# A change to a kernel

A Trainium2 kernel in Tile for eight cores. Each change is traced through the code before it is run; then its result is given, and at the end why.

## The inputs

From the reference program:

~~~python
kernel_name = 'mk_prb_d1_jaxref_r4_26b9dd'
~~~

The reference program's inputs, by name, type and shape, before any split over the cores:

~~~text
L0_attn_x: bfloat16 [2, 2048, 256]
L0_attn_context: bfloat16 [2, 512, 256]
L0_attn_Wqkvu: bfloat16 [1024, 256]
L0_attn_bqkvu: bfloat16 [1024]
L0_attn_Wout: bfloat16 [256, 256]
L0_attn_bout: bfloat16 [256]
L0_attn_theta: bfloat16 [16, 1, 16]
L0_attn_ln_w: bfloat16 [256]
L0_attn_ln_b: bfloat16 [256]
L0_ffn_W_r: bfloat16 [256, 256]
L0_ffn_W_k: bfloat16 [256, 256]
L0_ffn_W_v: bfloat16 [256, 256]
L0_ffn_mu_r: bfloat16 [256]
L0_ffn_mu_k: bfloat16 [256]
~~~

## The kernel

This version passes the check below.

~~~python
import math
import ml_dtypes
import numpy as np
import concourse.bass as bass
from concourse import mybir
from concourse.libnrt import PhysicalAddress, get_dma_mask_from_physical, logical_to_physical_core_id
F32 = mybir.dt.float32
BF = mybir.dt.bfloat16
AF = mybir.ActivationFunctionType
OP = mybir.AluOpType
ET = mybir.EngineType
CORES = ("core_a", "core_b", "hbm")
NC = 8
EPS = 1e-5
TWO_PI = 6.283185
MAGIC = 12582912.0
def input_shard_spec():
    return {
        "L0_attn_x": (None, CORES, None),
        "L0_attn_Wout": (CORES, None),
        "L0_ffn_W_r": (CORES, None),
        "L0_ffn_W_k": (CORES, None),
        "L0_ffn_W_v": (CORES, None),
    }
def _consts():
    p = np.arange(128)
    c = np.zeros((128, 100), np.float32)
    for core in range(1, NC):
        c[:, core * 8 + core - 1] = 1.0
    c[:, 64:68] = (p[:, None] // 32 == np.arange(4)[None, :])
    c[:, 68:100] = ((p[:, None] // 16) % 2 == (np.arange(32)[None, :] // 16))
    return c
def _turns():
    w = np.arange(2048, dtype=np.float64) / (2.0 * math.pi)
    rows = []
    for _ in range(3):
        piece = w.astype(ml_dtypes.bfloat16)
        rows.append(piece)
        w = w - piece.astype(np.float64)
    return np.stack(rows)
def kernel(tc, ins, outs):
    nc = tc.nc
    nc.scalar.preload_act_table_set("silu_and_others")
    cdram = nc.inline_tensor(_consts(), name="cst_f32")
    pdram = nc.inline_tensor(_turns(), name="turns_bf")
    with tc.sbuf_pool(name="cp", bufs=1) as cp, tc.psum_pool(name="ps", bufs=8) as pp, tc.manual_schedule():
        _body(tc, nc, cp, pp, ins, outs[0], cdram, pdram)
def _body(tc, nc, cp, pp, ins, out, cdram, pdram):
    x = ins["L0_attn_x"]
    bq = ins["L0_attn_bqkvu"]
    def psum(dt=F32):
        return pp.tile([128, 512 if dt == F32 else 1024], dt, name="ps", tag="ps")
    def sb(shape, dt, name):
        return cp.tile(shape, dt, name=name)
    xs = [sb([128, 2, 256], BF, f"x{b}") for b in range(2)]
    wkv = sb([128, 4, 256], BF, "wkv")
    wqu = sb([128, 4, 256], BF, "wqu")
    wb = sb([128, 256], BF, "wb")
    cst = sb([128, 100], F32, "cst")
    turns = sb([3, 2048], BF, "turns")
    theta3 = sb([3, 256], BF, "theta3")
    mur = sb([4, 128], BF, "mur")
    pvr = sb([12, 128], BF, "pvr")
    bkr = sb([1, 256], BF, "bkr")
    bvb = sb([128, 256], BF, "bvb")
    boutb = sb([128, 256], BF, "boutb")
    W = ins["L0_attn_Wqkvu"]
    D = nc.sync.dma_start
    D(out=xs[0][:], in_=x[0].rearrange("(t p) d -> p t d", p=128))
    D(out=theta3[:], in_=ins["L0_attn_theta"][:, :, :].flatten().unsqueeze(0).broadcast_to([3, 256]))
    D(out=turns[:], in_=pdram[:, :])
    D(out=xs[1][:], in_=x[1].rearrange("(t p) d -> p t d", p=128))
    D(out=wkv[:], in_=W[256:768, :].rearrange("(r p) d -> p r d", p=128))
    D(out=boutb[:], in_=ins["L0_attn_bout"][:].unsqueeze(0).broadcast_to([128, 256]))
    D(out=bkr[:], in_=bq[256:512].unsqueeze(0))
    D(out=wb[96:128, :], in_=ins["L0_ffn_W_v"][:, :])
    D(out=bvb[:], in_=bq[512:768].unsqueeze(0).broadcast_to([128, 256]))
    D(out=wqu[:, 0:2, :], in_=W[0:256, :].rearrange("(r p) d -> p r d", p=128))
    D(out=wqu[:, 2:4, :], in_=W[768:1024, :].rearrange("(r p) d -> p r d", p=128))
    for i, n in enumerate(("L0_ffn_mu_r", "L0_ffn_mu_k")):
        D(out=mur[2 * i:2 + 2 * i, :], in_=ins[n][:].rearrange("(c p) -> c p", p=128))
    D(out=cst[:], in_=cdram[:, :])
    D(out=pvr[0:8, :], in_=bq[:].rearrange("(c p) -> c p", p=128))
    for i, n in enumerate(("L0_attn_ln_w", "L0_attn_ln_b")):
        D(out=pvr[8 + 2 * i:10 + 2 * i, :], in_=ins[n][:].rearrange("(c p) -> c p", p=128))
    zed = sb([128, 512], BF, "zed")
    nc.vector.memset(zed[:], 0.0)
    ones = sb([1, 128], BF, "ones")
    nc.vector.memset(ones[:], 1.0)
    mhalf = sb([128, 2], F32, "mhalf")
    nc.vector.memset(mhalf[:], -0.5)
    halfpi = sb([128, 1], F32, "halfpi")
    nc.vector.memset(halfpi[:], math.pi / 2)
    magic = sb([128, 1], F32, "magic")
    nc.vector.memset(magic[:], MAGIC)
    ident = sb([128, 128], BF, "ident")
    def fill(n, cols=512):
        w = psum()
        for _ in range(n):
            nc.tensor.matmul(w[:, 0:cols], zed[:, 0:128], zed[:, 0:cols], start=True, stop=True)
    fill(3)
    pid_pe = nc.tensor.partition_id()
    fill(2)
    mask4 = cst[:, 64:68]
    mask2 = cst[:, 68:100]
    wkvT = sb([128, 2, 4, 128], BF, "wkvT")
    wquT = sb([128, 2, 4, 128], BF, "wquT")
    wtb = sb([128, 8, 2, 4, 32], BF, "wtb")
    sall = [sb([128, 8, 130], BF, f"sall{b}") for b in range(2)]
    pieces = [(0, 0, 0, 64), (0, 0, 64, 64), (0, 1, 0, 128)] + [(1, t, 64 * h, 64) for t in range(2) for h in range(2)]
    ybig = [sb([pc[3], 7, 256], BF, f"ybig{i}") for i, pc in enumerate(pieces)]
    ym = [sb([128, 2, 256], BF, f"ym{b}") for b in range(2)]
    xnT = [sb([128, 2, 258], BF, f"xnT{b}") for b in range(2)]
    WO, RV, KV, WV = 0, 1, 2, 3
    with tc.collective(
        replica_groups=[list(range(NC))],
        shared_outs=[wtb[:], sall[0][:], sall[1][:]] + [y[:] for y in ybig],
        sems=10,
    ) as cc:
        nc.gpsimd.memset(ident[:], 0.0)
        nc.gpsimd.affine_select(out=ident[:], in_=ident[:], compare_op=OP.not_equal, fill=1.0, base=0, pattern=[[-1, 128]], channel_multiplier=1)
        for i, n in enumerate(("L0_attn_Wout", "L0_ffn_W_r", "L0_ffn_W_k")):
            nc.gpsimd.dma_start(out=wb[32 * i:32 * i + 32, :], in_=ins[n][:, :])
        V, A, P, T = nc.vector, nc.scalar, nc.gpsimd, nc.tensor
        yT = sb([128, 512], F32, "yT")
        ns = sb([128, 512], F32, "ns")
        ab = sb([128, 512], F32, "ab")
        tab = sb([128, 2, 2, 256], BF, "tab")
        tabT = sb([128, 2, 2, 256], BF, "tabT")
        pturn = psum()
        for t in range(2):
            T.matmul(pturn[:, 256 * t:256 * t + 256], turns[:, bass.ds(pid_pe * 256 + 128 * t, 128)], theta3[:], start=True, stop=True)
        A.activation(yT[:], pturn[:], AF.Identity, bias=magic[:])
        def w_t(src, rs=range(4)):
            pw = psum(BF)
            for r in rs:
                for c in range(2):
                    T.transpose(pw[:, 512 * c + 128 * r:512 * c + 128 * r + 128], src[:, r, 128 * c:128 * c + 128], ident[:])
            return pw
        mv1 = [sb([128, 2, 2], F32, f"mv{b}") for b in range(2)]
        rs1 = [sb([128, 2], F32, f"rs{b}") for b in range(2)]
        def stats_a(st, src):
            for t in range(2):
                V.bn_stats(st[:, t, :], src[t])
        def stats_b(st, mv, ve, rs, between=None):
            for t in range(2):
                V.bn_aggr(mv[:, t, :], st[:, t, :])
                if between:
                    next(between)
            V.tensor_scalar(ve[:], mv[:, :, 1], EPS, None, OP.add)
            P.tensor_tensor(rs[:], ve[:], mhalf[:], OP.pow)
        st1 = [sb([128, 2, 6], F32, f"st{b}") for b in range(2)]
        ve1 = [sb([128, 2], F32, f"ve{b}") for b in range(2)]
        def ln_stats_a(b):
            stats_a(st1[b], [xs[b][:, t, :] for t in range(2)])
        def ln_stats_b(b):
            stats_b(st1[b], mv1[b], ve1[b], rs1[b])
        xnl = [sb([128, 2, 256], BF, f"xn{b}") for b in range(2)]
        def ln_apply(b):
            for t in range(2):
                V.tensor_scalar(xnl[b][:, t, :], xs[b][:, t, :], mv1[b][:, t, 0:1], rs1[b][:, t:t + 1], OP.subtract, OP.mult)
        def transposes4(dst, src):
            for t in range(2):
                for c in range(2):
                    T.transpose(dst[:, c, 128 * t:128 * t + 128], src(t, c), ident[:])
        def x_t(b):
            pt = psum(BF)
            ptv = pt[:, 0:512].rearrange("p (c n) -> p c n", c=2)
            transposes4(ptv, lambda t, c: xnl[b][:, t, 128 * c:128 * c + 128])
            return ptv
        sk = [sb([128, 2, 256], BF, f"sk{b}") for b in range(2)]
        vt = [sb([128, 2, 256], BF, f"vt{b}") for b in range(2)]
        kp = [sb([128, 2, 2, 256], BF, f"kp{b}") for b in range(2)]
        msgS = [sb([128, 130], BF, f"msgS{b}") for b in range(2)]
        def kv_bias():
            pks = [psum(), psum()]
            for pk in pks:
                T.matmul(pk[:, 0:256], ones[:], bkr[:], start=True, stop=False)
            return pks, psum()
        def kv_mm(b, pk):
            pks, pv_ = pk
            def lhs(t, c):
                return xnT[b][:, c, 2 + 128 * t:130 + 128 * t]
            for t in range(2):
                for c in range(2):
                    T.matmul(pv_[:, 256 * t:256 * t + 256], lhs(t, c), wkvT[:, c, 2:4, :], start=(c == 0), stop=(c == 1))
            for t in range(2):
                for c in range(2):
                    T.matmul(pks[t][:, 0:256], lhs(t, c), wkvT[:, c, 0:2, :], start=False, stop=(c == 1))
        def kv_act(b, t, pk):
            A.activation(sk[b][:, t, :], pk[0][t][:, 0:256], AF.Silu)
        def kv_v(b, pk):
            V.tensor_tensor(vt[b][:], pk[1][:].rearrange("p (t n) -> p t n", t=2), bvb[:].unsqueeze(1).broadcast_to([128, 2, 256]), OP.add)
        def kv_rot(b, t):
            V.tensor_tensor(kp[b][:, :, t, :], sk[b][:, t, :].unsqueeze(1).broadcast_to([128, 2, 256]), tab[:, :, t, :], OP.mult)
        def s_mm(b):
            pS = psum()
            pSv = pS[:, 0:128].rearrange("p (q n) -> p q n", q=4)
            for t in range(2):
                for q in range(4):
                    c, g = q // 2, q % 2
                    for j in range(4):
                        o = 128 * c + 32 * j
                        T.matmul(
                            pSv[32 * j:32 * j + 32, q, :], kp[b][:, g, t, o:o + 32], vt[b][:, t, o:o + 32],
                            start=(t == 0 and q == 0), stop=(t == 1), skip_group_check=True, tile_position=(0, 32 * j),
                        )
            return pSv
        def s_msg(b, pSv):
            V.tensor_tensor(msgS[b][:, 0:128].rearrange("p (q n) -> p q n", q=4), pSv, mask2.unsqueeze(1).broadcast_to([128, 4, 32]), OP.mult)
        def s_send(b):
            cc.remote_dma_broadcast_einops(sall[b][:], msgS[b][:], remote_sem=cc.sems[1 + b], repeat="R p n -> S p R n")
            cc.wait_inc(cc.sems[1 + b], 16, acquire=[sall[b][:]])
        def proj_t(b, r0):
            ps = [psum(), psum()]
            for m in range(2):
                for c in range(2):
                    T.matmul(ps[m][:, 0:256], wquT[:, c, r0 + m, :], xnT[b][:, c, 2:258], start=(c == 0), stop=(c == 1))
            return ps
        qs = [sb([128, 2, 256], BF, f"qs{b}") for b in range(2)]
        qp = [sb([128, 2, 2, 256], BF, f"qp{b}") for b in range(2)]
        ut = [sb([128, 2, 256], BF, f"ut{b}") for b in range(2)]
        wow = sb([128, 2, 256], BF, "wow")
        wob = sb([128, 2, 256], BF, "wob")
        def q_act(b, ps):
            for m in range(2):
                A.activation(qs[b][:, m, :], ps[m][:, 0:256], AF.Silu, bias=pv[:, m:m + 1])
        def u_act(b, ps):
            for m in range(2):
                A.activation(ut[b][:, m, :], ps[m][:, 0:256], AF.Identity, bias=pv[:, 6 + m:7 + m])
        def wout_scale(i, dst, cs=(0, 1)):
            for c in cs:
                P.tensor_scalar(dst[:, c, :].rearrange("p (r n) -> p r n", r=8), wtb[:, :, c, WO, :], pv[:, 8 + 2 * i + c:9 + 2 * i + c], 1.0, OP.mult, OP.mult)
        dx = [sb([128, 2, 256], BF, f"dx{b}") for b in range(2)]
        mx = [[sb([128, 2, 256], BF, f"mx{b}{w}") for w in range(2)] for b in range(2)]
        mix = [[sb([128, 2, 256], BF, f"mix{b}{w}") for w in range(2)] for b in range(2)]
        def shift_diff(eng, b):
            eng.tensor_tensor(dx[b][:, :, 1:256], xnT[b][:, :, 3:258], xnT[b][:, :, 2:257], OP.subtract)
        def shift_mul(eng, b, w, cs=(0, 1)):
            for c in cs:
                if eng is A:
                    eng.activation(mx[b][w][:, c, 1:256], dx[b][:, c, 1:256], AF.Copy, scale=mu[:, w, c:c + 1])
                elif eng is P:
                    eng.tensor_scalar(mx[b][w][:, c, 1:256], dx[b][:, c, 1:256], mu[:, w, c:c + 1], 1.0, OP.mult, OP.mult)
                else:
                    eng.tensor_scalar(mx[b][w][:, c, 1:256], dx[b][:, c, 1:256], mu[:, w, c:c + 1], None, OP.mult)
        def shift_add(eng, b, w):
            eng.tensor_tensor(mix[b][w][:, :, 1:256], mx[b][w][:, :, 1:256], xnT[b][:, :, 2:257], OP.add)
        def boundary(b):
            tmp = sb([128, 2, 8], F32, f"btmp{b}")
            xp = sb([128, 2], F32, f"xp{b}")
            d0 = sb([128, 2], F32, f"d0{b}")
            m0 = sb([128, 2, 2], F32, f"m0{b}")
            V.tensor_tensor(tmp[:], sall[b][:, :, 128:130].rearrange("p r c -> p c r"), prevm[:].unsqueeze(1).broadcast_to([128, 2, 8]), OP.mult)
            yield
            V.tensor_reduce(xp[:], tmp[:], mybir.AxisListType.X, OP.add)
            yield
            V.tensor_tensor(d0[:], xnT[b][:, :, 2], xp[:], OP.subtract)
            yield
            V.tensor_tensor(m0[:], mu[:], d0[:].unsqueeze(1).broadcast_to([128, 2, 2]), OP.mult)
            yield
            for w in (1, 0):
                V.tensor_tensor(mix[b][w][:, :, 0], m0[:, w], xp[:], OP.add)
                yield
        def ffn_r(b):
            pr = psum()
            for t in range(2):
                for c in range(2):
                    T.matmul(pr[:, 256 * t:256 * t + 256], mix[b][0][:, c, 128 * t:128 * t + 128], wtb[:, :, c, RV, :], start=(c == 0), stop=(c == 1))
            return pr
        def ffn_k(b):
            pk = psum()
            for m in range(2):
                for c in range(2):
                    for j in range(4):
                        T.matmul(pk[32 * j:32 * j + 32, 256 * m:256 * m + 256], wtb[:, 4 * m + j, c, KV, :], mix[b][1][:, c, :], start=(c == 0), stop=(c == 1), skip_group_check=True, tile_position=(0, 32 * j))
            return pk
        kr = [sb([128, 512], BF, f"kr{b}") for b in range(2)]
        k2 = [sb([128, 2, 256], BF, f"k2{b}") for b in range(2)]
        rt = [sb([128, 512], BF, f"rt{b}") for b in range(2)]
        f = [sb([128, 512], F32, f"f{b}") for b in range(2)]
        def ffn_v(b):
            pw = psum()
            for t in range(2):
                for c in range(2):
                    T.matmul(pw[:, 256 * t:256 * t + 256], k2[b][:, c, 128 * t:128 * t + 128], wtb[:, :, c, WV, :], start=(c == 0), stop=(c == 1))
            return pw
        def s_sum(b):
            ps = psum()
            for r in range(8):
                T.matmul(ps[:, 0:128], ident[:], sall[b][:, r, 0:128], start=(r == 0), stop=(r == 7))
            return ps
        Dd = [sb([128, 4, 4, 32], BF, f"D{b}") for b in range(2)]
        def expand(b, ps):
            V.tensor_tensor(
                Dd[b][:], ps[:, 0:128].rearrange("p (q n) -> p q n", q=4).unsqueeze(2).broadcast_to([128, 4, 4, 32]),
                mask4.unsqueeze(1).unsqueeze(3).broadcast_to([128, 4, 4, 32]), OP.mult)
        def out_mm(b):
            pos = []
            for t in range(2):
                po = psum()
                for c in range(2):
                    for g in range(2):
                        T.matmul(po[:, 128 * c:128 * c + 128], qp[b][:, g, c, 128 * t:128 * t + 128], Dd[b][:, 2 * c + g].rearrange("p j n -> p (j n)"), start=(g == 0), stop=(g == 1))
                pos.append(po)
            return pos
        mv2 = [sb([128, 2, 2], F32, f"mv2{b}") for b in range(2)]
        rs2 = [sb([128, 2], F32, f"rs2{b}") for b in range(2)]
        on = [sb([128, 2, 256], BF, f"on{b}") for b in range(2)]
        z = [sb([128, 2, 256], BF, f"z{b}") for b in range(2)]
        def out_stats(b, pos, between=None):
            st = sb([128, 2, 6], F32, f"st2{b}")
            stats_a(st, [po[:, 0:256] for po in pos])
            if between:
                next(between)
            stats_b(st, mv2[b], sb([128, 2], F32, f"ve2{b}"), rs2[b], between)
        dg = [sb([128, 2, 128], BF, f"dg{b}") for b in range(2)]
        def out_centre(b, t, pos):
            A.activation(on[b][:, t, :], pos[t][:, 0:256], AF.Identity, scale=-1.0, bias=mv2[b][:, t, 0:1])
        def out_diag(b, t):
            V.tensor_scalar(dg[b][:, t, :], ident[:], rs2[b][:, t:t + 1], -1.0, OP.mult, OP.mult)
        def out_t(b, t):
            pt = psum()
            for c in range(2):
                T.matmul(pt[:, 128 * c:128 * c + 128], on[b][:, t, 128 * c:128 * c + 128], dg[b][:, t, :], start=True, stop=True, skip_group_check=True)
            return pt
        def out_gate(b, t, pt):
            V.tensor_tensor(z[b][:, :, 128 * t:128 * t + 128], pt[:, 0:256].rearrange("p (c n) -> p c n", c=2), ut[b][:, :, 128 * t:128 * t + 128], OP.mult)
        xb = [sb([128, 2, 256], BF, f"xb{b}") for b in range(2)]
        def x_bias(b):
            P.tensor_tensor(xb[b][:], xs[b][:], boutb[:].unsqueeze(1).broadcast_to([128, 2, 256]), OP.add)
        def residual_x(b, ts):
            pz = psum()
            sl = slice(256 * ts[0], 256 * ts[-1] + 256)
            T.matmul(pz[:, sl], ident[:], xb[b][:].rearrange("p t n -> p (t n)")[:, sl], start=True, stop=False, skip_group_check=True)
            return pz
        def residual_u(b, ts, pz):
            for t in ts:
                for c in range(2):
                    T.matmul(pz[:, 256 * t:256 * t + 256], ut[b][:, c, 128 * t:128 * t + 128], wob[:, c, :], start=False, stop=False, skip_group_check=True)
        def out_proj(b, t, pz):
            for c in range(2):
                T.matmul(pz[:, 256 * t:256 * t + 256], z[b][:, c, 128 * t:128 * t + 128], wow[:, c, :], start=False, stop=(c == 1), skip_group_check=True)
        def result(b, t, pz):
            V.tensor_tensor(ym[b][:, t, :], pz[:, 256 * t:256 * t + 256], f[b][:, 256 * t:256 * t + 256], OP.add)
        def square(b):
            A.activation(k2[b][:].rearrange("p c n -> p (c n)"), kr[b][:], AF.Square)
        def ffn_f(b, pw, t):
            sl = slice(256 * t, 256 * t + 256)
            V.scalar_tensor_tensor(f[b][:, sl], rt[b][:, sl], 1.0, pw[:, sl], OP.add, OP.mult)
        def send():
            for arm in tc.SwitchCoreId([ET.Pool, ET.SP], n=512):
                r = arm.logical % 8
                first = arm.logical - r
                phys = [logical_to_physical_core_id(first + k, arm.node_id_4, trn_type="TRN2") for k in range(8)]
                pa = PhysicalAddress.from_phys(phys[0])
                masks = [get_dma_mask_from_physical(p, phys[0]) for p in phys]
                total = sum(bin(m).count("1") for m in masks[1:])
                if r:
                    for i, (b, t, p0, n) in enumerate(pieces):
                        cc.remote_dma(ybig[i][:, r - 1, :], ym[b][p0:p0 + n, t, :], remote_sem=cc.sems[3 + i], pid=pa.pnc, routing_id=pa.rid, dma_engine_mask=masks[r])
                else:
                    rows = [out[b].rearrange("(r t p) d -> t p r d", p=128, t=2) for b in range(2)]
                    for i, (b, t, p0, n) in enumerate(pieces):
                        if i in (2, 3):
                            nc.sync.dma_start(out=out[b, 0:256].rearrange("(t p) d -> p t d", p=128), in_=ym[b][:])
                        cc.wait_inc(cc.sems[3 + i], total, acquire=[ybig[i][:]])
                        nc.sync.dma_start(out=rows[b][t, p0:p0 + n, 1:8], in_=ybig[i][:])
        pv = sb([128, 12], F32, "pv")
        mu = sb([128, 2, 2], F32, "mu")
        msgB = sb([128, 2, 4, 32], BF, "msgB")
        prevm = sb([128, 8], F32, "prevm")
        def xn1(t):
            V.tensor_scalar(xnl[1][:, t, :], xs[1][:, t, :], mv1[1][:, t, 0:1], rs1[1][:, t:t + 1], OP.subtract, OP.mult)
        ln_stats_a(0)
        ln_stats_b(0)
        ln_stats_a(1)
        pid_pool = P.partition_id()
        x_bias(0)
        fill(2)
        pwv = w_t(wkv, (2, 3))
        pwk = w_t(wkv, (0, 1))
        ln_apply(0)
        V.scalar_tensor_tensor(ns[:], yT[:], MAGIC, pturn[:], OP.subtract, OP.subtract)
        def wkv_half(copy, r, p):
            copy(wkvT[:, :, r:r + 2, :], p[:].rearrange("p (c r n) -> p c r n", c=2, r=4)[:, :, r:r + 2, :])
        wkv_half(A.copy, 2, pwv)
        wkv_half(A.copy, 0, pwk)
        ptx = x_t(0)
        pB = psum(BF)
        for c in range(2):
            T.transpose(pB[:, 128 * c:128 * c + 128], wb[:, 128 * c:128 * c + 128], ident[:])
        pBv = pB[:, 0:256].rearrange("p (c w n) -> p c w n", c=2, w=4)
        pkb = kv_bias()
        V.bn_aggr(mv1[1][:, 0, :], st1[1][:, 0, :])
        V.tensor_copy(xnT[0][:, :, 2:258], ptx)
        V.bn_aggr(mv1[1][:, 1, :], st1[1][:, 1, :])
        V.tensor_scalar(ab[:].bitcast(mybir.dt.uint32), ns[:].bitcast(mybir.dt.uint32), 0x7FFFFFFF, None, OP.bitwise_and)
        V.tensor_scalar(ve1[1][:], mv1[1][:, :, 1], EPS, None, OP.add)
        P.tensor_tensor(rs1[1][:], ve1[1][:], mhalf[:], OP.pow)
        V.tensor_copy(msgB[:], pBv)
        cc.remote_dma_broadcast_einops(wtb[:], msgB[:], remote_sem=cc.sems[0], repeat="R p c w n -> S p R c w n")
        cc.wait_inc(cc.sems[0], 16, acquire=[wtb[:]])
        shift_diff(P, 0)
        A.activation(tab[:, 1].rearrange("p t n -> p (t n)"), ns[:], AF.Sin, scale=-TWO_PI)
        kv_mm(0, pkb)
        A.activation(tab[:, 0].rearrange("p t n -> p (t n)"), ab[:], AF.Sin, scale=-TWO_PI, bias=halfpi[:])
        kv_act(0, 0, pkb)
        kv_act(0, 1, pkb)
        P.tensor_copy(prevm[:], cst[:, bass.ds(pid_pool * 8, 8)])
        x_bias(1)
        pw2 = w_t(wqu)
        pt2 = psum(BF)
        for g in (1, 0):
            ptv = pt2[:, 512 * g:512 * g + 512].rearrange("p (c n) -> p c n", c=2)
            transposes4(ptv, lambda t, c: tab[:, g, t, 128 * c:128 * c + 128])
        pM = psum(BF)
        T.transpose(pM[:, 0:4], mur[:, :], ident[0:4, 0:4])
        A.copy(msgS[0][:, 128:130], xnT[0][:, :, 257])
        kv_v(0, pkb)
        xn1(0)
        kv_rot(0, 0)
        kv_rot(0, 1)
        A.copy(wquT[:].rearrange("p c r n -> p (c r n)"), pw2[:])
        pS = s_mm(0)
        xn1(1)
        V.tensor_copy(mu[:], pM[:, 0:4].rearrange("p (w c) -> p w c", w=2))
        s_msg(0, pS)
        s_send(0)
        shift_mul(P, 0, 1)
        shift_add(P, 0, 1)
        ptx = x_t(1)
        A.copy(tabT[:].rearrange("p g c n -> p (g c n)"), pt2[:])
        pkb = kv_bias()
        V.tensor_copy(xnT[1][:, :, 2:258], ptx)
        kv_mm(1, pkb)
        shift_diff(V, 1)
        pP = psum(BF)
        T.transpose(pP[:, 0:12], pvr[:, :], ident[0:12, 0:12])
        pq = proj_t(0, 0)
        A.copy(msgS[1][:, 128:130], xnT[1][:, :, 257])
        kv_act(1, 0, pkb)
        kv_act(1, 1, pkb)
        A.copy(pv[:], pP[:, 0:12])
        q_act(0, pq)
        bd0 = boundary(0)
        shift_mul(V, 1, 1)
        kv_v(1, pkb)
        kv_rot(1, 0)
        next(bd0)
        kv_rot(1, 1)
        next(bd0)
        wout_scale(1, wob, (0,))
        def q_rot(eng, b, g, cs=slice(0, 2)):
            eng.tensor_tensor(qp[b][:, g, cs], qs[b][:, cs], tabT[:, g, cs], OP.mult)
        q_rot(P, 0, 0, slice(0, 1))
        psum0 = s_sum(0)
        pS = s_mm(1)
        next(bd0)
        expand(0, psum0)
        pu = proj_t(0, 2)
        s_msg(1, pS)
        s_send(1)
        shift_mul(P, 0, 0)
        shift_add(P, 1, 1)
        wout_scale(1, wob, (1,))
        u_act(0, pu)
        q_rot(V, 0, 1)
        q_rot(V, 0, 0, slice(1, 2))
        next(bd0)
        next(bd0)
        next(bd0)
        pq = proj_t(1, 0)
        pos = out_mm(0)
        q_act(1, pq)
        pkf = ffn_k(0)
        pu1 = proj_t(1, 2)
        bd1 = boundary(1)
        st2 = [sb([128, 2, 6], F32, f"st2{b}") for b in range(2)]
        ve2 = [sb([128, 2], F32, f"ve2{b}") for b in range(2)]
        def bns(b, t, pos):
            V.bn_stats(st2[b][:, t, :], pos[t][:, 0:256])
        def aggr(b, t):
            V.bn_aggr(mv2[b][:, t, :], st2[b][:, t, :])
        def rstd(b):
            V.tensor_scalar(ve2[b][:], mv2[b][:, :, 1], EPS, None, OP.add)
            P.tensor_tensor(rs2[b][:], ve2[b][:], mhalf[:], OP.pow)
        bns(0, 0, pos)
        bns(0, 1, pos)
        aggr(0, 0)
        shift_add(V, 0, 0)
        aggr(0, 1)
        q_rot(V, 1, 0)
        rstd(0)
        wout_scale(0, wow, (0, 1))
        shift_mul(A, 1, 0)
        A.activation(kr[0][:], pkf[:], AF.Relu, scale=math.sqrt(0.5))
        out_centre(0, 0, pos)
        out_centre(0, 1, pos)
        q_rot(V, 1, 1)
        psum1 = s_sum(1)
        next(bd1)
        expand(1, psum1)
        out_diag(0, 0)
        out_diag(0, 1)
        next(bd1)
        square(0)
        next(bd1)
        pr = ffn_r(0)
        shift_add(P, 1, 0)
        u_act(1, pu1)
        A.activation(rt[0][:], pr[:], AF.Tanh, scale=0.5)
        pz = [residual_x(0, (0,)), residual_x(0, (1,))]
        pos1 = out_mm(1)
        pt0 = out_t(0, 0)
        pt1 = out_t(0, 1)
        pw = ffn_v(0)
        residual_u(0, (0,), pz[0])
        bns(1, 0, pos1)
        out_gate(0, 0, pt0)
        next(bd1)
        bns(1, 1, pos1)
        next(bd1)
        ffn_f(0, pw, 0)
        aggr(1, 0)
        aggr(1, 1)
        next(bd1)
        out_centre(1, 0, pos1)
        out_centre(1, 1, pos1)
        rstd(1)
        out_proj(0, 0, pz[0])
        residual_u(0, (1,), pz[1])
        pkf = ffn_k(1)
        result(0, 0, pz[0])
        out_gate(0, 1, pt1)
        out_proj(0, 1, pz[1])
        pr = ffn_r(1)
        A.activation(kr[1][:], pkf[:], AF.Relu, scale=math.sqrt(0.5))
        square(1)
        A.activation(rt[1][:], pr[:], AF.Tanh, scale=0.5)
        ffn_f(0, pw, 1)
        out_diag(1, 0)
        out_diag(1, 1)
        result(0, 1, pz[1])
        pz0 = residual_x(1, (0,))
        pz1 = residual_x(1, (1,))
        pt0 = out_t(1, 0)
        pt1 = out_t(1, 1)
        pw = ffn_v(1)
        residual_u(1, (0,), pz0)
        out_gate(1, 0, pt0)
        out_gate(1, 1, pt1)
        ffn_f(1, pw, 0)
        out_proj(1, 0, pz0)
        residual_u(1, (1,), pz1)
        out_proj(1, 1, pz1)
        result(1, 0, pz0)
        ffn_f(1, pw, 1)
        result(1, 1, pz1)
        send()
~~~

## The check

Each version is built for the chip and then run in the instruction-level simulator with its race detector on. The run must end, and the outputs must be finite and agree with the reference within bounds. A version can fail by a data race, a semaphore race, a deadlock, NaN or inf, wrong values, a read of memory that it has not written, or a refusal by the build. The simulator fills memory that was never written with NaN and refuses most reads of bytes that still belong to an earlier tile. Tile gives a tile its slot at its first write; tiles of one tag take their slots in the order in which the code first writes them, while other ready work may be reordered; a deadlock over slots is found when the kernel is built.

## Change 1, to the kernel above

~~~diff
--- before.py
+++ after.py
@@ -272,8 +272,7 @@
             pk = psum()
             for m in range(2):
                 for c in range(2):
-                    for j in range(4):
-                        T.matmul(pk[32 * j:32 * j + 32, 256 * m:256 * m + 256], wtb[:, 4 * m + j, c, KV, :], mix[b][1][:, c, :], start=(c == 0), stop=(c == 1), skip_group_check=True, tile_position=(0, 32 * j))
+                    T.matmul(pk[:, 256 * m:256 * m + 256], wtb[:, 4 * m:4 * m + 4, c, KV, :], mix[b][1][:, c, :], start=(c == 0), stop=(c == 1), skip_group_check=True)
             return pk
         kr = [sb([128, 512], BF, f"kr{b}") for b in range(2)]
         k2 = [sb([128, 2, 256], BF, f"k2{b}") for b in range(2)]
~~~

### Trace

1. The diff has one hunk, in `ffn_k`. The four-way loop over `j` goes, and each (m, c) now issues one matmul. Its stationary operand is `wtb[:, 4 * m:4 * m + 4, c, KV, :]`, its output is `pk[:, 256 * m:256 * m + 256]`, and `tile_position` is gone. It touches the PSUM tile `pk` (tag `ps`), reads `wtb` and `mix[b][1]`, and adds no semaphore, tag or tile.

2. Shapes. `wtb` is [128, 8, 2, 4, 32] in bf16, so along a partition r steps 256 elements, c 128, w 32 and n 1. The new stationary operand is [128, 4, 32] with steps 256 and 1 from offset 1024m + 128c + 64 (KV = 2). That gives K = 128 and 128 columns. The moving operand `mix[b][1][:, c, :]` is [128, 256] and the output is [128, 256] fp32. 128 columns is the array width, and 256 fp32 is 1024 bytes, half a 2 KiB bank.

3. Does each column reach the same partition as before? Column 32j + n of the new operand is `wtb[:, 4m+j, c, KV, n]`. The old matmul j put column n on partition 32j + n. For m=0: j=0, n=0 gives rank 0 on partition 0; j=1, n=5 gives rank 1 on partition 37; j=3, n=31 gives rank 3 on partition 127. For m=1, j=2, n=0 gives rank 6 on partition 64. Every value keeps its place, so `square` and `ffn_v` read the same layout.

4. Are the reads in bounds? The largest offset is m=1, c=1, j=3, n=31: 1024 + 128 + 64 + 768 + 31 = 2015, below 2048. The slice 4:8 ends at the eighth rank.

5. Do the accumulation flags still work? The order is (m0,c0,start), (m0,c1), (m1,c0,start), (m1,c1,stop). The first start clears the whole bank over four quadrants and overwrites columns 0–255. The second matmul finds those bits set and adds. The start at m=1 clears the bank's bits again, columns 0–255 included, but only bits and not data, and nothing accumulates there later. Columns 256–511 are overwritten, then added to. The sum over c is complete for both halves.

6. Can two TensorE writes collide in the bank? The hazard is between different row tiles. All four matmuls now use the full array with K = 128, and the Trainium skill's TensorE page says matmuls start and complete in program order. The number of writers per bank falls from sixteen to four.

7. Is a stationary operand with two free dimensions legal? This is the one new form: the other stationary operands in the printed code slice to one free run. `wtb[:, :, c, RV, :]` in `ffn_r` has the same strided form, but as the moving operand. The Trainium skill's SBUF page describes an engine operand as one start address with step and count pairs, and reports stationary bf16 reads with a later step working on trn2. A step of 256 fits the 16-bit field, and the partition dimension is untouched. The start offset is a whole number of bf16 elements.

8. Fast weight load now applies, since the count is 128 and the dtype is bf16. The skill lists a column-step range of -1,023 to 1,024; here the inner step is 1 and each 32-column chunk is one rank. How a chunk step is derived from a two-level pattern the skill does not say. That is a code-generation matter, and no printed line makes the builder reject it.

9. Is the default tile position consistent? The operands and the output all start at partition 0 with 128 rows and columns, as in `proj_t`, which passes no `tile_position`. `skip_group_check=True` also appears without a tile position in `out_t`.

10. Are the reads ordered? `wtb` is acquired by `cc.wait_inc(cc.sems[0], 16, acquire=[wtb[:]])`, written earlier than both `ffn_k` calls. Tile tracks the read by access, and the new access covers the union of the four old ones. `mix[b][1]` gets columns 1–255 from `shift_add` and column 0 from `boundary`. For b=0 all six `next(bd0)` precede `ffn_k(0)`. For b=1, six `next(bd1)` precede `ffn_k(1)`, the w=1 column being written at the fifth.

11. Slots: `pk = psum()` stays, with its first write at the same code position, so the order of the eight `ps` slots is unchanged and no new slot cycle arises.

12. Weighing: values, flags, bounds and ordering all close. The riskiest access is the two-level stationary pattern; the operand model of step 7 closes it, leaving a builder refusal as the remaining possibility. The forecast is that the version passes.

Verdict before the run: it passes the check (chance of passing: 80 in 100).

### Result

The version was refused by the build.

~~~text
AssertionError: matmul: the stationary operand (lhsT) lowers to [[2048, 128], [256, 4], [1, 32]], which must be a [K, M] pattern with exactly one free dimension (got 3 dims including the partition dim); slice or rearrange lhsT so its free dims merge (the compiler back end: "RHS AP can only have one free dimension")
~~~

## Trying a fix

The message says that the stationary operand lowers to [[2048, 128], [256, 4], [1, 32]], while only one free dimension is allowed. In `wtb` ([128, 8, 2, 4, 32]) a rank steps 2 * 4 * 32 = 256 elements, but one rank's KV columns fill only 32, so `4 * m:4 * m + 4` cannot merge with the last dimension. The new lhsT line in `ffn_k` set this off; the four-way loop had read one run of 32. No other printed lhsT has two free runs. The repair can supply 128 adjacent columns in rank order. Packing the KV columns once into a tile, read at 128m, does so and keeps the single matmul. Laying `wtb` out anew would touch the broadcast and every other reader.

~~~diff
--- before.py
+++ after.py
@@ -221,4 +221,5 @@
         qp = [sb([128, 2, 2, 256], BF, f"qp{b}") for b in range(2)]
         ut = [sb([128, 2, 256], BF, f"ut{b}") for b in range(2)]
+        wkf = sb([128, 2, 256], BF, "wkf")
         wow = sb([128, 2, 256], BF, "wow")
         wob = sb([128, 2, 256], BF, "wob")
@@ -273,5 +274,5 @@
             for m in range(2):
                 for c in range(2):
-                    T.matmul(pk[:, 256 * m:256 * m + 256], wtb[:, 4 * m:4 * m + 4, c, KV, :], mix[b][1][:, c, :], start=(c == 0), stop=(c == 1), skip_group_check=True)
+                    T.matmul(pk[:, 256 * m:256 * m + 256], wkf[:, c, 128 * m:128 * m + 128], mix[b][1][:, c, :], start=(c == 0), stop=(c == 1), skip_group_check=True)
             return pk
         kr = [sb([128, 512], BF, f"kr{b}") for b in range(2)]
@@ -464,4 +465,6 @@
         shift_add(P, 1, 1)
         wout_scale(1, wob, (1,))
+        for c in range(2):
+            P.tensor_copy(wkf[:, c, :].rearrange("p (r n) -> p r n", r=8), wtb[:, :, c, KV, :])
         u_act(0, pu)
         q_rot(V, 0, 1)
~~~

The lhsT is now one run of 128 bf16 elements, and column 128m + 32j + n still holds rank 4m + j. Both copies stand on Pool after `s_send(1)` and before `ffn_k(0)`; they read `wtb` after its acquire, in the strided form of `wout_scale`, and need nothing from a later matmul, so no cycle arises. The tile adds 1024 bytes per partition. What remains is a fault that the refusal hid, which seems unlikely. Chance of passing: 91 in 100.

The patched version passed the check.

The run confirms that the patched version builds and agrees with the reference; it was not run on a chip. The patch cures the fault: the operand itself is now one run, and each (m, c) keeps its single full-width matmul. It gives up 1024 bytes per partition and some freedom to overlap, since `ffn_k(0)` now waits for two Pool copies that stand behind `shift_add(P, 1, 1)` and `wout_scale(1, wob, (1,))`.

## Why change 1 failed

The deciding rule comes from the message: the stationary operand must be a [K, M] pattern "with exactly one free dimension". Two free dimensions merge only if the outer step equals the inner count times the inner step, which rank-strided columns of `wtb` do not satisfy. What protected `ffn_k` before the change was its loop over `j`, whose index `4 * m + j` fixed the rank.

On a chip. The build refuses this version, so no program exists and nothing reaches a chip.

The trace in hindsight. Step 7 went wrong. It asked the right question, "Is a stationary operand with two free dimensions legal?", but closed it on the general operand model and on measured stationary reads with a later step. These show how the engine addresses an operand, not what the build admits for lhsT. Step 8 then said "no printed line makes the builder reject it", though the absence of a refusal in the code settles nothing. Step 12 repeated the error when it let step 7 close the riskiest access and left a builder refusal as a mere remaining possibility.

The printed code gave a warning: `wtb[:, :, c, RV, :]` and `wtb[:, :, c, WV, :]` are moving operands, while the other stationary slices, such as `wquT[:, c, r0 + m, :]`, are one run each. Step 7 noticed this contrast and passed over it.

Step 5 calls only (m1,c1) a stop; `stop=(c == 1)` also marks (m0,c1), which changes nothing here.

To carry over. When a change gives a matmul a new stationary slice, as in merging several matmuls into one, lower lhsT to its step and count pairs and check that the free dimensions merge into one; a strided pattern accepted as a moving operand is no evidence for the stationary one.
